# A change to a kernel

A Trainium2 kernel in raw Bass. Each change is traced through the code before it is run; then its result is given, and at the end why.

## The inputs

From the reference program:

~~~python
kernel_name = 'mk_gnn_ffn_d1_gnn_r8_6e23d5'
~~~

The reference program's inputs, by name, type and shape:

~~~text
x: float32 [6250, 256]
src: int32 [100000]
dst: int32 [100000]
edge_attr_256: float32 [100000, 256]
L0_gnn_W1: float32 [512, 256]
L0_gnn_b1: float32 [256]
L0_gnn_W2: float32 [256, 256]
L0_gnn_b2: float32 [256]
L0_gnn_W3: float32 [256, 256]
L0_gnn_b3: float32 [256]
L0_ffn_W_fx: float32 [256, 512]
L0_ffn_b_fx: float32 [512]
L0_ffn_W_x: float32 [256, 512]
L0_ffn_b_x: float32 [512]
L0_ffn_W_slice: float32 [64, 64]
L0_ffn_b_slice: float32 [64]
L0_ffn_W_q: float32 [64, 64]
L0_ffn_W_k: float32 [64, 64]
L0_ffn_W_v: float32 [64, 64]
L0_ffn_W_out: float32 [512, 256]
L0_ffn_b_out: float32 [256]
L0_ffn_temperature: float32 [1, 8, 1, 1]
~~~

## The kernel

This version passes the check below. Parts that the changes do not touch are left out, as marked.

~~~python
from contextlib import ExitStack
import concourse.bass as bass
from concourse import mybir
F32 = mybir.dt.float32
BF16 = mybir.dt.bfloat16
I32 = mybir.dt.int32
ALU = mybir.AluOpType
ACT = mybir.ActivationFunctionType
AX = mybir.AxisListType
P = 128
UNROLL = 4
WINDOW = 64
ROWS_PER_PART = 2
GROUP = P * ROWS_PER_PART
CHUNK_GROUPS = 4
CHUNK_PAIRS = CHUNK_GROUPS // 2
SUBTILES = CHUNK_GROUPS * ROWS_PER_PART
SUM_BANKS = (0, 1)
TURN_BANKS = (2, 3, 6, 7)
# ... lines 20 to 29 stand in the diff
        step(t, t % UNROLL, t // UNROLL)
    with eng.Fori(peel_front, peel_front + loop_trips) as i:
        for s in range(UNROLL):
            step(i * UNROLL + s, s, i)
    for t in range((peel_front + loop_trips) * UNROLL, total):
        step(t, t % UNROLL, t // UNROLL)
def build(nc, x, dst, edges, w1, b1, w2, b2, w3, b3, w_fx, b_fx, w_x, b_x, w_slice, b_slice,
          w_q, w_k, w_v, w_out, b_out, temperature, out):
    N, F = x.shape
    E = edges.shape[0]
    KF = F // P
    H = temperature.shape[1]
    D, G = w_slice.shape
    S = H * G
# ... lines 44 to 47 left out
    GROUPS = -(-E // GROUP)
    LAST_EDGES = E - (GROUPS - 1) * GROUP
    LAST_PARTS = LAST_EDGES // ROWS_PER_PART
    CHUNKS = -(-GROUPS // CHUNK_GROUPS)
    CHUNK_EDGES = CHUNK_GROUPS * GROUP
# ... lines 53 to 60 stand in the diff
    CLEAR_A = KF * AGG * 5 // 8
    SCALE = float(D) ** -0.5
    assert F == KF * P and P == 2 * G and D == G and S == 512 and AGG >= N + WINDOW
    assert LAST_EDGES % ROWS_PER_PART == 0 and 2 * EDGE_TRIPS == TILES - 1
    MLP_CHUNKS = (TILES - 1) // 4
    with ExitStack() as ctx:
        def sb(name, shape, dt=F32):
            return ctx.enter_context(nc.sbuf_tensor(name, shape, dt))
        def sem(name):
            return ctx.enter_context(nc.semaphore(name))
        x_sb = sb("x_sb", [P, TILES, F])
        big = sb("big", [P, KF * AGG + KF * NPAD])
        agg = big[:, 0:KF * AGG].rearrange("p (h n) -> p h n", h=KF)
# ... lines 74 to 83 stand in the diff
        h2_t = part(1024, 1024).rearrange("p (m n) -> p m n", m=KF)
        wfx_sb = part(2048, 1024).rearrange("p (k n) -> p k n", k=KF)
        wout_sb = part(3072, 1024).rearrange("p (j n) -> p j n", j=PAIRS)
        bout_bc = part(4096, 256)
        bfx_bc = part(4352, 256).rearrange("p (j c) -> p j c", j=PAIRS)
# ... lines 89 to 112 left out
        hot = side[:, 0:UNROLL * SUBTILES * WINDOW].rearrange("p (b t n) -> p b t n", b=UNROLL, t=SUBTILES)
        win_sb = side[:, 2048:3072].rearrange("p (b n) -> p b n", b=2)
# ... lines 115 to 131 left out
        bsl_bc = fold_mem[:, 132:196]
        temp_bc = fold_mem[:, 196:204]
        inv_temp = fold_mem[:, 204:212]
# ... lines 135 to 144 stand in the diff
        b1_sb = sb("b1_sb", [P, KF])
        b2_sb = sb("b2_sb", [P, KF])
        half = sb("half", [P, UNROLL])
        row_no = sb("row_no", [P, 1])
        row_ok = sb("row_ok", [P, 1])
# ... lines 150 to 157 left out
        mean2 = sb("mean2", [P, TILES])
        rstd2 = sb("rstd2", [P, TILES])
        carrier = sb("carrier", [P, 1])
        mx = sb("mx", [P, UNROLL, H])
# ... lines 162 to 172 stand in the diff
        edge_in = [sem(f"edge_in{s}") for s in range(UNROLL)]
        x_in = sem("x_in")
        x_tail_in = sem("x_tail_in")
        fold_in = sem("fold_in")
        mlp_in = sem("mlp_in")
# ... lines 178 to 181 left out
        dst_clear = sem("dst_clear")
# ... lines 183 to 185 left out
        agg_clear = sem("agg_clear")
        prep_v = sem("prep_v")
        prep_t = sem("prep_t")
        hot_ready = sem("hot_ready")
        win_psum = sem("win_psum")
        win_ready = sem("win_ready")
        sums_ready = sem("sums_ready")
        groups_added = sem("groups_added")
# ... lines 194 to 204 left out
        gen_e_in = sem("gen_e_in")
        gen_d_in = sem("gen_d_in")
        gen_v = sem("gen_v")
        gen_hot = sem("gen_hot")
        gen_sums = sem("gen_sums")
        gen_group = sem("gen_group")
# ... lines 211 to 249 left out
        y_out = [sem(f"y_out{q}") for q in range(2)]
        block = ctx.enter_context(nc.Block())
        def tiles_of(t0, n):
# ... lines 253 to 280 stand in the diff
                    sp.dma_start(ring[:, s, 0:TAIL_GROUPS - 1].rearrange("p g k f -> p g (k f)"),
                                 edges[e0:e1, :].rearrange("(g p k) f -> p g (k f)", p=P,
                                                           k=ROWS_PER_PART)).then_inc(edge_in[s], 16)
                    sp.dma_start(ring[0:LAST_PARTS, s, TAIL_GROUPS - 1].rearrange("p k f -> p (k f)"),
                                 edges[e1:E, :].rearrange("(p k) f -> p (k f)",
                                                          k=ROWS_PER_PART)).then_inc(edge_in[s], 16)
                if isinstance(c, int) and c == 0:
                    rest_of_dst()
                if isinstance(c, int) and c == 3:
                    sp.wait_ge(x_clear, 1)
                    sp.dma_start(x_sb[0:LAST_ROWS, TILES - 1, :], x[(TILES - 1) * P:N, :]).then_inc(x_tail_in, 16)
                if s == 0 and before(c, FULL_CHUNKS - 1):
                    if past(c, UNROLL):
                        sp.wait_ge(x_in, i * 16)
# ... lines 295 to 318 stand in the diff
            sp.dma_start(wx, w_x.rearrange("(k p) n -> p k n", p=P)).then_inc(fold_in, 16)
            sp.dma_start(bx_col, b_x.rearrange("(j p) -> p j", p=P), allow_slow_non_contiguous=True).then_inc(fold_in, 16)
            sp.dma_start(bsl_bc, b_slice.rearrange("(a g) -> a g", a=1).broadcast_to([P, G])).then_inc(fold_in, 16)
            sp.dma_start(temp_bc, temperature.rearrange("a h b c -> a (h b c)").broadcast_to([P, H])
# ... lines 323 to 328 left out
            sp.dma_start(bout_bc, b_out.rearrange("(a n) -> a n", a=1).broadcast_to([P, F])).then_inc(late_in, 16)
# ... lines 330 to 336 left out
            def store(t, s, i):
# ... lines 338 to 341 left out
                elif isinstance(t, int) and t == TILES - 1:
                    sp.wait_ge(y_ready, TILES)
                    sp.dma_start(out[t * P:N, :], o_sb[0:LAST_ROWS, s, :]).then_inc(y_out[0], 16)
            run_steps(sp, store, TILES, 0, MLP_CHUNKS)
            sp.wait_ge(y_out[0], 16 * (MLP_CHUNKS + 1))
            sp.wait_ge(y_out[1], 16 * MLP_CHUNKS)
# ... lines 348 to 354 stand in the diff
                               pattern=[[-1, P]], channel_multiplier=1).then_inc(consts, 1)
            pool.iota(iota_w[:, :], [[1, WINDOW]], base=0, channel_multiplier=0,
                      allow_small_or_imprecise_dtypes=True).then_inc(consts, 1)
# ... lines 358 to 365 left out
            pool.memset(big[:, CLEAR_A:KF * AGG], 0.0).then_inc(agg_clear, 1)
            pool.wait_ge(consts, 7)
            def rstd(mv, dest, n, ready, tiles_ready, step_sem, done, count):
                pool.wait_ge(ready, tiles_ready)
                pool.tensor_tensor(var_e[:, 0:n], mv, eps[:, 0:n], ALU.add).then_inc(step_sem, 1)
# ... lines 371 to 388 left out
            def add_b3(i, n):
                pool.tensor_tensor(tiles_of(i * 4, n), tiles_of(i * 4, n),
                                   b3_bc.unsqueeze(1).broadcast_to([P, n, F]), ALU.add).then_inc(xb3_ready, 1)
# ... lines 392 to 395 left out
            pool.wait_ge(h1x_ready, 2 * (EDGE_TRIPS + 1))
# ... lines 397 to 408 left out
            def soft_step(t, s, i):
                if before(t, TILES):
                    pool.wait_ge(max_ready, t + 1)
                    v = soft[:, s, :].rearrange("p (h g) -> p h g", h=H)
                    pool.tensor_tensor(v, v, mx[:, s, :].unsqueeze(2).broadcast_to([P, H, G]),
                                       ALU.subtract).then_inc(shifted, 1)
# ... lines 415 to 417 left out
                if past(t, 1) and before(t, TILES + 1):
                    pool.wait_ge(sw_ready, t)
                    pool.wait_ge(sw_summed, t)
                    pool.tensor_tensor(sw_sum, sw_sum, soft[:, (s - 1) % UNROLL, :], ALU.add).then_inc(sw_summed, 1)
# ... lines 422 to 428 left out
            def residual(t, s, i):
                if past(t, UNROLL):
                    pool.wait_ge(y_ready, t - UNROLL + 1)
                pool.tensor_tensor(xo[:, s, :], x_sb[:, bass.ds(t, 1), :].rearrange("p a f -> p (a f)"),
                                   bout_bc, ALU.add).then_inc(xo_ready, 1)
            run_steps(pool, residual, TILES, 1, MLP_CHUNKS - 1)
        @block.scalar
        def _(act):
            act.dma_start(w1a_sb[:, :, :], w1[0:F, :].rearrange("(k p) n -> p k n", p=P)).then_inc(mlp_in, 16)
            act.dma_start(b1_sb[:, :], b1.rearrange("(m p) -> p m", p=P), allow_slow_non_contiguous=True).then_inc(mlp_in, 16)
            act.dma_start(b2_sb[:, :], b2.rearrange("(m p) -> p m", p=P), allow_slow_non_contiguous=True).then_inc(mlp_in, 16)
            act.wait_ge(agg_clear, 1)
            act.activation(big[:, 0:CLEAR_A], zero[:, 0:1].broadcast_to([P, CLEAR_A]), ACT.Copy).then_inc(agg_clear, 1)
            act.wait_ge(mlp_in, 16 * 3)
# ... lines 443 to 447 left out
            def copy_ln_t(i, n, bank):
                act.wait_ge(ln_tp, i + 1)
                act.activation(ln_t[:, :, 0:n * P], ps[:, bank, :].rearrange("p (k c) -> p k c", k=KF)[:, :, 0:n * P],
                               ACT.Copy).then_inc(ln_t_ready, 1)
            def copy_h1x(i, n, m, bank):
# ... lines 453 to 461 stand in the diff
                    elif s == 1:
                        copy_ln_t(i - 1, 2, 4)
# ... lines 464 to 470 stand in the diff
            copy_ln_t(EDGE_TRIPS, 1, 7)
            copy_h1x(EDGE_TRIPS, 1, 0, 5)
            copy_h1x(EDGE_TRIPS, 1, 1, 6)
            def relus(i, cols, halves):
                act.wait_ge(h1_sum, i + 1)
                act.activation(h1_t[:, :, 0:cols], h1_t[:, :, 0:cols], ACT.Relu).then_inc(h1_ready, 1)
# ... lines 477 to 482 left out
            def copy_xn_t(t, b):
                act.wait_ge(tp_ready, t + 1)
                act.activation(xn_t[:, b], ps[:, 2 + b, 0:2 * P].rearrange("p (k n) -> p k n", k=KF),
                               ACT.Copy).then_inc(xn_t_ready, 1)
            def soft_step(t, s, i):
                if past(t, 3):
                    act.wait_ge(sw_tp, t - 2)
                    act.activation(sw_t[:, :, bass.ds((t - 3) * P, P)],
                                   ps[:, 6 + (s - 3) % 2, :].rearrange("p (j n) -> p j n", j=PAIRS),
                                   ACT.Copy).then_inc(sw_t_ready, 1)
# ... lines 493 to 503 left out
            act.activation(s_t[:, 1, :], ps[:, 5, :], ACT.Copy).then_inc(att_a, 1)
            act.wait_ge(att_clear, 2)
            act.wait_ge(att_p, 1)
            act.activation(q_t[0:D, :], ps[0:D, 0, :], ACT.Copy, scale=SCALE).then_inc(att_a, 1)
# ... lines 508 to 510 left out
            act.activation(vw, ps[:, 4:6, :].rearrange("p b (j f) -> p (b j) f", f=F), ACT.Copy).then_inc(att_a, 1)
            act.wait_ge(att_t, 6)
            act.activation(a_blk[G:2 * G, :, G:2 * G], ps[G:2 * G, 6, 0:PAIRS * G].rearrange("p (j g) -> p j g", j=PAIRS),
                           ACT.Copy).then_inc(att_a, 1)
            def stage_step(t, s, i):
# ... lines 516 to 519 left out
                act.activation(stage[:, s, :].rearrange("p (j n) -> p j n", j=PAIRS),
                               sw_t[:, :, bass.ds(t * P, P)], ACT.Copy).then_inc(staged, 1)
# ... lines 522 to 524 left out
        def _(dve):
            done = [0]
            def then(ins):
                ins.then_inc(prep_v, 1)
# ... lines 529 to 572 stand in the diff
                dve.bn_stats(bn6[:, a, :], x_sb[:, bass.ds(i * 2 + a, 1), :].rearrange("p a f -> p (a f)")
                             ).then_inc(bn_done, 1)
            def norm_sums(i, n):
                dve.wait_ge(bn_done, i * 2 + n)
# ... lines 577 to 596 stand in the diff
                    if s < 2:
                        norm_stats(i, s)
                    if s == 1:
                        norm_sums(i, 2)
                if isinstance(c, int) and c == FULL_CHUNKS - 2:
                    dve.wait_ge(x_tail_in, 16)
# ... lines 603 to 610 stand in the diff
                for n in range(512 // WINDOW):
                    dve.tensor_scalar(g_iota[:, n * WINDOW:(n + 1) * WINDOW], iota_w[:, :], float(n * WINDOW), None,
# ... lines 613 to 644 stand in the diff
                dve.tensor_tensor(h1_t[:, :, 0:cols], ps[:, 0:2, 0:cols], h1x[:, :, bass.ds(i * 4 * P, cols)],
                                  ALU.add).then_inc(h1_sum, 1)
            def residual(i, n):
                if past(i, 1):
# ... lines 649 to 651 left out
                rows = tiles_of(i * 4, n)
                dve.tensor_tensor(rows, rows, ps[:, 4:6, :].rearrange("p b (t f) -> p (b t) f", f=F)[:, 0:n, :],
                                  ALU.add).then_inc(x2_ready, 1)
# ... lines 655 to 664 left out
                dve.tensor_copy(mean2[:, bass.ds(i * 4, n)], mv4[:, 0:n, 0]).then_inc(mean2_ready, 1)
# ... lines 666 to 672 left out
            dve.wait_ge(h1x_ready, 2 * EDGE_TRIPS)
# ... lines 674 to 698 left out
            dve.wait_ge(h1x_ready, 2 * (EDGE_TRIPS + 1))
# ... lines 700 to 706 left out
            def soft_step(t, s, i):
# ... lines 708 to 713 left out
                if before(t, TILES):
# ... lines 715 to 718 left out
                    dve.tensor_tensor(soft[:, s, :], ps[:, s % 2, :], c_bc, ALU.add).then_inc(biased, 1)
                    dve.wait_ge(biased, t + 1)
                    dve.tensor_reduce(mx[:, s, :], heads(soft[:, s, :]), AX.X, ALU.max).then_inc(max_ready, 1)
                if past(t, 1):
                    r = (s - 1) % UNROLL
                    dve.wait_ge(exp_ready, t)
                    dve.tensor_reduce(sm[:, r, :], heads(soft[:, r, :]), AX.X, ALU.add).then_inc(total_ready, 1)
# ... lines 726 to 731 left out
                    dve.tensor_tensor(heads(soft[:, r, :]), heads(soft[:, r, :]),
                                      rc[:, r, :].unsqueeze(2).broadcast_to([P, H, G]), ALU.mult).then_inc(sw_ready, 1)
# ... lines 734 to 757 left out
            for hh in range(2):
                rows = slice(hh * G, (hh + 1) * G)
# ... lines 760 to 769 left out
            for hh in range(2):
                rows = slice(hh * D, (hh + 1) * D)
# ... lines 772 to 775 left out
            dve.tensor_reduce(att_mx[0:G, :], sp3, AX.X, ALU.max).then_inc(biased, 1)
# ... lines 777 to 793 left out
            def finish(t, s, i):
# ... lines 795 to 798 left out
                dve.tensor_tensor(o_sb[:, s, :], ps[:, s, 0:F], xo[:, s, :], ALU.add).then_inc(y_ready, 1)
            run_steps(dve, finish, TILES, 1, MLP_CHUNKS - 1)
        @block.tensor
        def _(pe):
            mm = nc.tensor.matmul
            tr = nc.tensor.transpose
            pe.wait_ge(consts, 7)
            def keep_busy(times, blocks, bank):
# ... lines 807 to 869 stand in the diff
                    for k in range(KF):
                        last = tr(ps[:, bank, k * 256 + a * P:k * 256 + (a + 1) * P], xn[:, a, k * P:(k + 1) * P],
                                  ident[:, :])
                last.then_inc(ln_tp, 1)
            def first_layer_x(i, n, m, bank=5):
                if m == 0:
                    pe.wait_ge(ln_t_ready, i + 1)
                for k in range(KF):
# ... lines 878 to 903 stand in the diff
                    for k in range(KF):
                        last = mm(ps[:, m, 0:cols], lhsT=w1b_sb[:, k, m * P:(m + 1) * P],
                                  rhs=agg[:, k, bass.ds(i * 4 * P, cols)], start=(k == 0), stop=(k == KF - 1))
# ... lines 907 to 1040 left out
            def project(t, s, i):
# ... lines 1042 to 1044 left out
                for j in range(PAIRS):
                    if isinstance(t, int) and t == 0 and j % 2 == 0:
                        pe.wait_ge(att_v, 18 + j // 2)
                    rows = stage[:, s, j * P:(j + 1) * P] if past(t, UNROLL) else sw_t[:, j, t * P:(t + 1) * P]
# ... lines 1049 to 1066 left out
~~~

## The check

Each version is built for the chip and then run in the instruction-level simulator with its race detector on. The run must end, and the outputs must be finite and agree with the reference within bounds. A version can fail by a data race, a semaphore race, a deadlock, NaN or inf, wrong values, a read of memory that it has not written, or a refusal by the build. The simulator fills memory that was never written with NaN and refuses most reads of bytes that still belong to an earlier tile.

## Change 1, to the kernel above

~~~diff
--- before.py
+++ after.py
@@ -20,10 +20,31 @@
 EPS_LN = 1e-5
 EPS_NORM = 1e-5
 CREDIT = 16
+WHOLE = 40
+PAIRED = 84
 def past(t, n):
     return not isinstance(t, int) or t >= n
 def before(t, n):
     return not isinstance(t, int) or t < n
+def sums_ahead(c, groups):
+    if isinstance(c, int):
+        return 2 * min(c, PAIRED) + CHUNK_GROUPS * max(0, c - PAIRED)
+    return c * 2 if groups == 2 else c * CHUNK_GROUPS - 2 * PAIRED
+def run_chunks(eng, step, peel_front, last_trip, total, apart=False):
+    for t in range(peel_front * UNROLL):
+        step(t, t % UNROLL, t // UNROLL, 1 if apart else 2)
+    loops = [(peel_front, WHOLE // UNROLL, 1), (WHOLE // UNROLL, PAIRED // UNROLL, 2)]
+    for lo, hi, groups in loops if apart else [(peel_front, PAIRED // UNROLL, 2)]:
+        with eng.Fori(lo, hi) as i:
+            for s in range(UNROLL):
+                step(i * UNROLL + s, s, i, groups)
+    for t in range(PAIRED, PAIRED + UNROLL):
+        step(t, t % UNROLL, t // UNROLL, CHUNK_GROUPS)
+    with eng.Fori(PAIRED // UNROLL + 1, last_trip) as i:
+        for s in range(UNROLL):
+            step(i * UNROLL + s, s, i, CHUNK_GROUPS)
+    for t in range(last_trip * UNROLL, total):
+        step(t, t % UNROLL, t // UNROLL, CHUNK_GROUPS)
 def run_steps(eng, step, total, peel_front, loop_trips):
     first = peel_front * UNROLL
     for t in range(first):
@@ -53,8 +74,9 @@
     FULL_CHUNKS = E // CHUNK_EDGES
     TAIL_GROUPS = GROUPS - FULL_CHUNKS * CHUNK_GROUPS
     EDGE_TRIPS = FULL_CHUNKS // UNROLL
-    GTILES = -(-GROUPS // P)
-    FULL_GTILES = GROUPS // P
+    PAIRED_TRIPS = PAIRED // UNROLL
+    FEW = CHUNKS - PAIRED
+    ALL_SUMS = 2 * PAIRED + CHUNK_GROUPS * (FULL_CHUNKS - PAIRED) + TAIL_GROUPS
     WIDE = 488
     WIDES = -(-(N + WINDOW) // WIDE)
     AGG = WIDE * WIDES
@@ -74,10 +96,11 @@
         h1x = big[:, KF * AGG:].rearrange("p (h n) -> p h n", h=KF)
         sw_t = big[:, 0:PAIRS * NPAD].rearrange("p (j n) -> p j n", j=PAIRS)
         tmp = big[:, KF * AGG:]
-        rel_g = tmp[:, 1024:2048].rearrange("p (t e) -> p t e", t=GTILES)
-        dst_i = tmp[:, 5000:6024].bitcast(I32).rearrange("p (t e) -> p t e", t=GTILES)
+        rel_one, rel_two, rel_few = [tmp[:, 1024 * n:1024 * (n + 1)] for n in (1, 2, 3)]
+        dst_one, dst_two, dst_few = [tmp[:, 2872 + 1024 * n:2872 + 1024 * (n + 1)].bitcast(I32) for n in (1, 2, 7)]
         ring_mem = sb("ring_mem", [P, UNROLL * CHUNK_GROUPS * ROWS_PER_PART * F])
         ring = ring_mem[:, :].rearrange("p (s g k f) -> p s g k f", s=UNROLL, g=CHUNK_GROUPS, k=ROWS_PER_PART)
+        ring8 = ring_mem[:, :].rearrange("p (s t f) -> p s t f", s=UNROLL, t=SUBTILES)
         def part(start, size):
             return ring_mem[:, start:start + size]
         h1_t = part(0, 1024).rearrange("p (m n) -> p m n", m=KF)
@@ -135,10 +158,11 @@
         ident = sb("ident", [P, P])
         ones = sb("ones", [P, 1])
         iota_w = sb("iota_w", [P, WINDOW])
-        rel = sb("rel", [P, CHUNKS * CHUNK_GROUPS, ROWS_PER_PART])
+        rel = sb("rel", [P, CHUNKS, SUBTILES])
         base_i = xn[:, 2:4, :].rearrange("p b f -> p (b f)").bitcast(I32)
-        base_col = sb("base_col", [P, GTILES])
-        far_col = sb("far_col", [P, GTILES])
+        base_col = sb("base_col", [P, 7])
+        base_one, base_two, base_few = base_col[0:WHOLE, 0:1], base_col[0:PAIRED - WHOLE, 1:3], base_col[0:FEW, 3:7]
+        far_col = sb("far_col", [P, 1])
         far_one = sb("far_one", [P, 1])
         zero = sb("zero", [P, 1])
         far_i = sb("far_i", [1, 2], I32)
@@ -162,11 +186,11 @@
         sm = sb("sm", [P, UNROLL, H])
         rc = sb("rc", [P, UNROLL, H])
         g_iota = part(2048, 512)
-        g_hot = part(2560, 1024).rearrange("p (k n) -> p k n", k=ROWS_PER_PART)
-        g_dst = part(3600, 2).bitcast(I32)
-        g_abs = part(3604, 2)
-        g_cov = part(3608, 2)
-        g_win = part(3612, 2)
+        g_hot = part(2560, 2048).rearrange("p (k n) -> p k n", k=UNROLL)
+        g_dst = part(4608, SUBTILES).bitcast(I32)
+        g_abs = part(4616, SUBTILES)
+        g_cov = part(4624, SUBTILES)
+        g_win = part(4632, SUBTILES)
         ps = ctx.enter_context(nc.psum_tensor("ps", [P, 8, 512], F32))
         dst_in = sem("dst_in")
         dst0_in = sem("dst0_in")
@@ -253,28 +277,31 @@
             return x_sb[:, bass.ds(t0, n), :]
         @block.sync
         def _(sp):
-            full = FULL_GTILES * P * GROUP
-            tile_edges = P * GROUP
-            sp.dma_start(dst_i[:, 0, :], dst[0:tile_edges].rearrange("(p e) -> p e", e=GROUP)).then_inc(dst0_in, 16)
+            def chunk_rows(c, groups):
+                rows = edges[bass.ds(c * CHUNK_EDGES, CHUNK_EDGES), :]
+                return rows.rearrange("(g p k) f -> p g (k f)", g=groups, p=P) if groups > 1 else rows.rearrange(
+                    "(p k) f -> p (k f)", p=P)
+            def slot(s, groups):
+                to = ring8[:, s].rearrange("p t f -> p (t f)")
+                return to.rearrange("p (g x) -> p g x", g=groups) if groups > 1 else to
+            sp.dma_start(dst_one[0:WHOLE, :], dst[0:WHOLE * CHUNK_EDGES].rearrange("(c e) -> c e", e=CHUNK_EDGES)
+                         ).then_inc(dst0_in, 16)
             def rest_of_dst():
-                sp.dma_start(dst_i[:, 1:FULL_GTILES, :],
-                             dst[tile_edges:full].rearrange("(t p e) -> p t e", p=P, e=GROUP)).then_inc(dst_in, 16)
+                sp.dma_start(dst_two[0:PAIRED - WHOLE, :], dst[WHOLE * CHUNK_EDGES:PAIRED * CHUNK_EDGES].rearrange(
+                    "(c e) -> c e", e=CHUNK_EDGES)).then_inc(dst_in, 16)
+                sp.dma_start(dst_few[0:FEW - 1, :], dst[PAIRED * CHUNK_EDGES:FULL_CHUNKS * CHUNK_EDGES].rearrange(
+                    "(c e) -> c e", e=CHUNK_EDGES)).then_inc(dst_in, 16)
+                row = dst.rearrange("(a e) -> a e", a=1)
+                tail = E - FULL_CHUNKS * CHUNK_EDGES
                 sp.wait_ge(dst_clear, 1)
-                whole = GROUPS - 1 - FULL_GTILES * P
-                sp.dma_start(dst_i[0:whole, FULL_GTILES, :],
-                             dst[full:full + whole * GROUP].rearrange("(p e) -> p e", e=GROUP)).then_inc(dst_in, 16)
-                row = dst.rearrange("(a e) -> a e", a=1)
-                sp.dma_start(dst_i[whole:whole + 1, FULL_GTILES, 0:LAST_EDGES],
-                             row[:, E - LAST_EDGES:E]).then_inc(dst_in, 16)
-                sp.dma_start(dst_i[whole:whole + 1, FULL_GTILES, LAST_EDGES:GROUP],
-                             row[:, E - (GROUP - LAST_EDGES):E]).then_inc(dst_in, 16)
-            def chunk(c, s, i):
+                sp.dma_start(dst_few[FEW - 1:FEW, 0:tail], row[:, E - tail:E]).then_inc(dst_in, 16)
+                sp.dma_start(dst_few[FEW - 1:FEW, tail:TAIL_GROUPS * GROUP],
+                             row[:, E - (TAIL_GROUPS * GROUP - tail):E]).then_inc(dst_in, 16)
+            def chunk(c, s, i, groups):
                 if past(c, UNROLL):
                     sp.wait_ge(win_psum, c - UNROLL + 1)
                 if before(c, FULL_CHUNKS):
-                    sp.dma_start(ring[:, s].rearrange("p g k f -> p g (k f)"),
-                                 edges[bass.ds(c * CHUNK_EDGES, CHUNK_EDGES), :].rearrange(
-                                     "(g p k) f -> p g (k f)", p=P, k=ROWS_PER_PART)).then_inc(edge_in[s], 16)
+                    sp.dma_start(slot(s, groups), chunk_rows(c, groups)).then_inc(edge_in[s], 16)
                 else:
                     e0 = FULL_CHUNKS * CHUNK_EDGES
                     e1 = (GROUPS - 1) * GROUP
@@ -295,24 +322,44 @@
                     sp.dma_start(tiles_of(i * 2, 2),
                                  x[bass.ds(i * (2 * P), 2 * P), :].rearrange("(t p) f -> p t f", p=P)
                                  ).then_inc(x_in, 16)
-            run_steps(sp, chunk, CHUNKS, 1, EDGE_TRIPS - 1)
+            run_chunks(sp, chunk, 1, EDGE_TRIPS, CHUNKS, apart=True)
             sp.wait_ge(win_psum, (FULL_CHUNKS // UNROLL) * UNROLL)
             sp.dma_start(w2_sb, w2.rearrange("(k p) n -> p k n", p=P)).then_inc(w23_in, 16)
             sp.dma_start(w3_sb, w3.rearrange("(k p) n -> p k n", p=P)).then_inc(w23_in, 16)
             sp.dma_start(w1b_sb, w1[F:2 * F, :].rearrange("(k p) n -> p k n", p=P)).then_inc(w1b_in, 16)
             sp.wait_ge(edges_done, 1)
             far = sp.value_load(far_i[0:1, 0:1], min_val=0, max_val=1)
-            def reload(g, parts):
-                sp.wait_ge(gen_group, g + 1)
-                rows = bass.ds(g * GROUP, parts * ROWS_PER_PART)
-                sp.dma_start(ring[0:parts, 0, 0].rearrange("p k f -> p (k f)"),
-                             edges[rows, :].rearrange("(p k) f -> p (k f)", k=ROWS_PER_PART)).then_inc(gen_e_in, 16)
-                sp.dma_start(g_dst[0:parts, :],
-                             dst[rows].rearrange("(p k) -> p k", k=ROWS_PER_PART)).then_inc(gen_d_in, 16)
+            def reload(c, groups):
+                sp.wait_ge(gen_group, c + 1)
+                sp.dma_start(slot(0, groups), chunk_rows(c, groups)).then_inc(gen_e_in, 16)
+                ids = dst[bass.ds(c * CHUNK_EDGES, CHUNK_EDGES)]
+                if groups > 1:
+                    sp.dma_start(g_dst.rearrange("p (g k) -> p g k", g=groups),
+                                 ids.rearrange("(g p k) -> p g k", g=groups, p=P)).then_inc(gen_d_in, 16)
+                else:
+                    sp.dma_start(g_dst, ids.rearrange("(p k) -> p k", p=P)).then_inc(gen_d_in, 16)
+            def reload_last():
+                e0 = FULL_CHUNKS * CHUNK_EDGES
+                e1 = (GROUPS - 1) * GROUP
+                n = (TAIL_GROUPS - 1) * ROWS_PER_PART
+                sp.wait_ge(gen_group, FULL_CHUNKS + 1)
+                sp.dma_start(ring[:, 0, 0:TAIL_GROUPS - 1].rearrange("p g k f -> p g (k f)"),
+                             edges[e0:e1, :].rearrange("(g p k) f -> p g (k f)", p=P, k=ROWS_PER_PART)
+                             ).then_inc(gen_e_in, 16)
+                sp.dma_start(ring[0:LAST_PARTS, 0, TAIL_GROUPS - 1].rearrange("p k f -> p (k f)"),
+                             edges[e1:E, :].rearrange("(p k) f -> p (k f)", k=ROWS_PER_PART)).then_inc(gen_e_in, 16)
+                sp.dma_start(g_dst[:, 0:n].rearrange("p (g k) -> p g k", k=ROWS_PER_PART),
+                             dst[e0:e1].rearrange("(g p k) -> p g k", p=P, k=ROWS_PER_PART)).then_inc(gen_d_in, 16)
+                sp.dma_start(g_dst[0:LAST_PARTS, n:n + ROWS_PER_PART],
+                             dst[e1:E].rearrange("(p k) -> p k", k=ROWS_PER_PART)).then_inc(gen_d_in, 16)
             with sp.If(far > 0):
-                with sp.Fori(0, GROUPS - 1) as g:
-                    reload(g, P)
-                reload(GROUPS - 1, LAST_PARTS)
+                with sp.Fori(0, WHOLE) as c:
+                    reload(c, 1)
+                with sp.Fori(WHOLE, PAIRED) as c:
+                    reload(c, 2)
+                with sp.Fori(PAIRED, FULL_CHUNKS) as c:
+                    reload(c, CHUNK_GROUPS)
+                reload_last()
             sp.wait_ge(edges_done, 2)
             sp.dma_start(b3_bc, b3.rearrange("(a n) -> a n", a=1).broadcast_to([P, F])).then_inc(b3_in, 16)
             sp.wait_ge(h1x_ready, 2 * (EDGE_TRIPS + 1))
@@ -348,7 +395,7 @@
         @block.gpsimd
         def _(pool):
             pool.memset(zero[:, :], 0.0).then_inc(agg_clear, 1)
-            pool.memset(dst_i[:, FULL_GTILES, :], 0).then_inc(dst_clear, 1)
+            pool.memset(dst_few[0:FEW, TAIL_GROUPS * GROUP:CHUNK_EDGES], 0).then_inc(dst_clear, 1)
             pool.memset(ident[:, :], 0.0).then_inc(consts, 1)
             pool.wait_ge(consts, 1)
             pool.affine_select(out=ident[:, :], in_=ident[:, :], compare_op=ALU.not_equal, fill=1.0, base=0,
@@ -453,9 +500,10 @@
                 act.wait_ge(h1x_psum, i * 2 + (m + 1))
                 act.activation(h1x[:, m, bass.ds(i * 2 * P, n * P)], ps[:, bank, m * 256:m * 256 + n * P],
                                ACT.Identity, bias=b1_sb[:, m:m + 1]).then_inc(h1x_ready, 1)
-            def evacuate(c, s, i):
+            def evacuate(c, s, i, groups):
+                cols = groups // 2 * F
                 act.wait_ge(win_psum, c + 1)
-                act.activation(win_sb[:, s % 2, :], ps[:, SUM_BANKS[s % 2], :], ACT.Copy).then_inc(win_ready, 1)
+                act.activation(win_sb[:, s % 2, 0:cols], ps[:, SUM_BANKS[s % 2], 0:cols], ACT.Copy).then_inc(win_ready, 1)
                 if past(c, UNROLL):
                     if s == 0:
                         norm_rows(i - 1, 2)
@@ -464,7 +512,7 @@
                     elif s == 3:
                         copy_h1x(i - 1, 2, 0, 5)
                         copy_h1x(i - 1, 2, 1, 4)
-            run_steps(act, evacuate, CHUNKS, 1, EDGE_TRIPS - 1)
+            run_chunks(act, evacuate, 1, EDGE_TRIPS, CHUNKS)
             norm_rows(EDGE_TRIPS, 1)
             copy_h1x(EDGE_TRIPS - 1, 2, 0, 5)
             copy_h1x(EDGE_TRIPS - 1, 2, 1, 4)
@@ -529,44 +577,52 @@
                 done[0] += 1
                 return done[0]
             def one_hot(c, b):
-                where = rel[:, bass.ds(c * CHUNK_GROUPS, CHUNK_GROUPS), :].rearrange("p g k -> p (g k)")
+                where = rel[:, bass.ds(c, 1), :].rearrange("p c t -> p (c t)")
                 shape = [P, SUBTILES, WINDOW]
                 dve.tensor_tensor(hot[:, b], iota_w[:, :].unsqueeze(1).broadcast_to(shape),
                                   where.unsqueeze(2).broadcast_to(shape), ALU.is_equal).then_inc(hot_ready, 1)
-            def relative(t0, n):
-                dve.wait_ge(prep_v, then(dve.tensor_reduce(base_col[:, t0:t0 + n], dst_i[:, t0:t0 + n, :], AX.X, ALU.min)))
-                dve.wait_ge(prep_v, then(dve.tensor_scalar(base_col[:, t0:t0 + n], base_col[:, t0:t0 + n], 0.0, float(N),
-                                                           ALU.max, ALU.min)))
-                for t in range(t0, t0 + n):
-                    made = then(dve.tensor_scalar(rel_g[:, t, :], dst_i[:, t, :], base_col[:, t:t + 1], None,
-                                                  ALU.subtract))
+            def relative(rows, base, ids, to):
+                n = base.shape[1]
+                of = ids[0:rows, :].rearrange("c (g e) -> c g e", g=n)
+                dve.wait_ge(prep_v, then(dve.tensor_reduce(base, of, AX.X, ALU.min)))
+                dve.wait_ge(prep_v, then(dve.tensor_scalar(base, base, 0.0, float(N), ALU.max, ALU.min)))
+                for g in range(n):
+                    made = then(dve.tensor_scalar(to[0:rows, :].rearrange("c (g e) -> c g e", g=n)[:, g, :], of[:, g, :],
+                                                  base[:, g:g + 1], None, ALU.subtract))
                 return made
-            def into_table(t0, n):
-                for k in range(ROWS_PER_PART):
-                    for t in range(t0, t0 + n):
-                        cols = min(P, CHUNKS * CHUNK_GROUPS - t * P)
-                        made = then(dve.tensor_copy(rel[:, t * P:t * P + cols, k], ps[:, 6 + k, t * P:t * P + cols]))
-                dve.wait_ge(prep_v, made)
+            def into_table(c0, n, bank):
+                return then(dve.tensor_copy(rel[:, c0:c0 + n, :],
+                                            ps[:, bank, 0:SUBTILES * n].rearrange("p (t c) -> p c t", c=n)))
             dve.wait_ge(dst0_in, 16)
-            relative(0, 1)
+            relative(WHOLE, base_one, dst_one, rel_one)
             dve.wait_ge(prep_t, 1)
-            into_table(0, 1)
+            dve.wait_ge(prep_v, into_table(0, WHOLE, 6))
             for c in range(3):
                 one_hot(c, c)
-            dve.wait_ge(dst_in, 16 * 4)
-            dve.wait_ge(prep_v, relative(1, GTILES - 1))
-            dve.wait_ge(prep_v, then(dve.tensor_reduce(far_col[:, :], rel_g, AX.X, ALU.max)))
-            then(dve.tensor_reduce(far_one[:, :], far_col[:, :], AX.X, ALU.max))
-            dve.wait_ge(prep_t, 2)
-            into_table(1, GTILES - 1)
-            dve.wait_ge(agg_clear, 3)
             dve.wait_ge(consts, 7)
             dve.tensor_scalar(row_ok[:, :], row_no[:, :], float(LAST_ROWS), None, ALU.is_lt).then_inc(groups_added, CREDIT)
-            dve.wait_ge(prep_t, 3)
-            then(dve.tensor_copy(base_i[0:1, :], ps[0:1, 5, :]))
-            dve.wait_ge(prep_v, then(dve.tensor_reduce(far_col[0:1, 0:1], ps[0:1, 4, 0:P], AX.X, ALU.max)))
-            table = then(dve.tensor_scalar(far_i[0:1, 0:1], far_col[0:1, 0:1], float(WINDOW), None, ALU.is_ge))
-            dve.wait_ge(prep_v, table)
+            bases_one = then(dve.tensor_copy(base_i[0:1, 0:2 * WHOLE].rearrange("a (c g) -> a c g", g=2),
+                                             ps[0:1, 7, 0:WHOLE].unsqueeze(2).broadcast_to([1, WHOLE, 2])))
+            dve.wait_ge(dst_in, 16 * 4)
+            relative(PAIRED - WHOLE, base_two, dst_two, rel_two)
+            relative(FEW, base_few, dst_few, rel_few)
+            dve.wait_ge(agg_clear, 3)
+            dve.wait_ge(prep_v, bases_one)
+            def rest_of_table():
+                dve.wait_ge(prep_t, 2)
+                into_table(WHOLE, PAIRED - WHOLE, 4)
+                into_table(PAIRED, FEW, 5)
+                then(dve.tensor_copy(base_i[0:1, 2 * WHOLE:2 * PAIRED].rearrange("a (c g) -> a c g", g=2),
+                                     ps[0:1, 5, 128:128 + 2 * (PAIRED - WHOLE)].rearrange("a (g c) -> a c g", g=2)))
+                made = then(dve.tensor_copy(
+                    base_i[0:1, 2 * PAIRED:2 * PAIRED + CHUNK_GROUPS * FEW].rearrange("a (c g) -> a c g", g=CHUNK_GROUPS),
+                    ps[0:1, 5, 256:256 + CHUNK_GROUPS * FEW].rearrange("a (g c) -> a c g", g=CHUNK_GROUPS)))
+                dve.wait_ge(prep_v, made)
+                then(dve.tensor_reduce(far_one[:, :], rel[:, :, :].rearrange("p c t -> p (c t)"), AX.X, ALU.max))
+            def far_flag():
+                dve.wait_ge(prep_t, 3)
+                dve.wait_ge(prep_v, then(dve.tensor_reduce(far_col[0:1, 0:1], ps[0:1, 5, 0:P], AX.X, ALU.max)))
+                then(dve.tensor_scalar(far_i[0:1, 0:1], far_col[0:1, 0:1], float(WINDOW), None, ALU.is_ge))
             base_regs = [dve.alloc_register(f"base{n}") for n in range(UNROLL * CHUNK_GROUPS)]
             base_of = [None] * len(base_regs)
             def norm_stats(i, a):
@@ -577,20 +633,25 @@
                 dve.tensor_copy(carrier[:, :], bn6[:, 0, 0:1])
                 for a in range(n):
                     dve.bn_aggr(mv1[:, a, :], bn6[:, a, :]).then_inc(mv1_ready, 1)
-            def chunk(c, s, i):
+            def chunk(c, s, i, groups):
+                if isinstance(c, int) and c == UNROLL:
+                    rest_of_table()
                 dve.wait_ge(sums_ready, c + 1)
                 if before(c, CHUNKS - 3):
                     one_hot(c + 3, (s + 3) % UNROLL)
                 if s == 0:
-                    dve.load(base_regs, base_i[0:1, bass.ds(i * (UNROLL * CHUNK_GROUPS), UNROLL * CHUNK_GROUPS)])
-                    for n, r in enumerate(base_regs):
+                    n_regs = min(UNROLL, CHUNKS - c) * groups if isinstance(c, int) else UNROLL * groups
+                    dve.load(base_regs[0:n_regs], base_i[0:1, bass.ds(sums_ahead(c, groups), n_regs)])
+                    for n, r in enumerate(base_regs[0:n_regs]):
                         base_of[n] = dve.snap(r, min_val=0, max_val=N)
-                for g in range(CHUNK_GROUPS if before(c, FULL_CHUNKS) else TAIL_GROUPS):
-                    dve.wait_ge(groups_added, c * CHUNK_GROUPS + (CREDIT + g))
-                    win = agg[:, :, bass.ds(base_of[s * CHUNK_GROUPS + g], WINDOW)]
+                for g in range(groups if before(c, FULL_CHUNKS) else TAIL_GROUPS):
+                    dve.wait_ge(groups_added, sums_ahead(c, groups) + (CREDIT + g))
+                    win = agg[:, :, bass.ds(base_of[s * groups + g], WINDOW)]
                     pair = ps[:, TURN_BANKS[s], (g // 2) * F:(g // 2 + 1) * F].rearrange("p (h n) -> p h n", h=KF)
                     dve.tensor_tensor(win, win, pair[:, :, (g % 2) * WINDOW:(g % 2 + 1) * WINDOW],
                                       ALU.add).then_inc(groups_added, 1)
+                if isinstance(c, int) and c == UNROLL + 1:
+                    far_flag()
                 if before(c, FULL_CHUNKS - 1):
                     if s == 0:
                         dve.wait_ge(x_in, i * 16 + 16)
@@ -603,8 +664,8 @@
                     norm_stats(EDGE_TRIPS, 0)
                     dve.wait_ge(rstd1_ready, EDGE_TRIPS)
                     norm_sums(EDGE_TRIPS, 1)
-            run_steps(dve, chunk, CHUNKS, 0, EDGE_TRIPS - 1)
-            dve.wait_ge(groups_added, CREDIT + GROUPS)
+            run_chunks(dve, chunk, 2, EDGE_TRIPS - 1, CHUNKS)
+            dve.wait_ge(groups_added, CREDIT + ALL_SUMS)
             dve.drain().then_inc(edges_done, 1)
             far = dve.value_load(far_i[0:1, 0:1], min_val=0, max_val=1)
             with dve.If(far > 0):
@@ -613,32 +674,33 @@
                                       ALU.add).then_inc(gen_v, 1)
                 dve.wait_ge(gen_v, 8)
                 dve.drain().then_inc(gen_group, 1)
-                PER_GROUP = 3 + WIDES
-                def far_group(g, parts):
-                    step = g * PER_GROUP + 8
-                    dve.wait_ge(gen_d_in, g * 16 + 16)
-                    dve.tensor_copy(g_abs[0:parts, :], g_dst[0:parts, :]).then_inc(gen_v, 1)
-                    dve.tensor_scalar(g_cov[0:parts, :], rel[0:parts, bass.ds(g, 1), :].rearrange("p g k -> p (g k)"),
+                PER_CHUNK = 3 + 2 * WIDES
+                def far_chunk(c, steps):
+                    ahead = c * PER_CHUNK + 8
+                    dve.wait_ge(gen_d_in, c * 16 + (16 if len(steps[1]) == UNROLL else 32))
+                    dve.tensor_copy(g_abs, g_dst).then_inc(gen_v, 1)
+                    dve.tensor_scalar(g_cov, rel[:, bass.ds(c, 1), :].rearrange("p c t -> p (c t)"),
                                       float(WINDOW), float(4 * AGG), ALU.is_lt, ALU.mult).then_inc(gen_v, 1)
-                    dve.wait_ge(gen_v, step + 2)
-                    dve.tensor_tensor(g_abs[0:parts, :], g_abs[0:parts, :], g_cov[0:parts, :], ALU.add).then_inc(gen_v, 1)
-                    for w in range(WIDES):
-                        dve.wait_ge(gen_v, step + (3 + w))
-                        dve.tensor_scalar(g_win[0:parts, :], g_abs[0:parts, :], float(w * WIDE), None,
-                                          ALU.subtract).then_inc(gen_v, 1)
-                        dve.wait_ge(gen_v, step + (4 + w))
-                        for k in range(ROWS_PER_PART):
-                            dve.tensor_scalar(g_hot[0:parts, k, :], g_iota[0:parts, :], g_win[0:parts, k:k + 1], None,
-                                              ALU.is_equal).then_inc(gen_hot, 1)
-                        dve.wait_ge(gen_sums, g * WIDES + (w + 1))
-                        view = agg[:, :, w * WIDE:(w + 1) * WIDE]
-                        last = dve.tensor_tensor(view, view, ps[:, 0:2, 0:WIDE], ALU.add)
-                        last.then_inc(groups_added, 1)
-                        dve.wait_ge(groups_added, g * WIDES + (CREDIT + GROUPS + w + 1))
+                    dve.wait_ge(gen_v, ahead + 2)
+                    dve.tensor_tensor(g_abs, g_abs, g_cov, ALU.add).then_inc(gen_v, 1)
+                    for half_of, tiles in enumerate(steps):
+                        for w in range(WIDES):
+                            turn = half_of * WIDES + w
+                            dve.wait_ge(gen_v, ahead + (3 + turn))
+                            dve.tensor_scalar(g_win, g_abs, float(w * WIDE), None, ALU.subtract).then_inc(gen_v, 1)
+                            dve.wait_ge(gen_v, ahead + (4 + turn))
+                            for t in tiles:
+                                dve.tensor_scalar(g_hot[:, t % UNROLL, :], g_iota, g_win[:, t:t + 1], None,
+                                                  ALU.is_equal).then_inc(gen_hot, 1)
+                            dve.wait_ge(gen_sums, c * (2 * WIDES) + (turn + 1))
+                            view = agg[:, :, w * WIDE:(w + 1) * WIDE]
+                            last = dve.tensor_tensor(view, view, ps[:, 0:2, 0:WIDE], ALU.add)
+                            last.then_inc(groups_added, 1)
+                            dve.wait_ge(groups_added, c * (2 * WIDES) + (CREDIT + ALL_SUMS + turn + 1))
                     dve.memset(g_cov, 0.0).then_inc(gen_group, 1)
-                with dve.Fori(0, GROUPS - 1) as g:
-                    far_group(g, P)
-                far_group(GROUPS - 1, LAST_PARTS)
+                with dve.Fori(0, FULL_CHUNKS) as c:
+                    far_chunk(c, [range(0, UNROLL), range(UNROLL, SUBTILES)])
+                far_chunk(FULL_CHUNKS, [range(0, UNROLL), range(UNROLL, UNROLL + ROWS_PER_PART)])
             dve.drain().then_inc(edges_done, 1)
             def add_h1(i, cols):
                 dve.wait_ge(l1_psum, i + 1)
@@ -807,63 +869,76 @@
                 for _ in range(times):
                     mm(ps[:, bank, 0:blocks * P].rearrange("p (a n) -> p a n", n=P), lhsT=ident[:, :],
                        rhs=ident[:, :].unsqueeze(1).broadcast_to([P, blocks, P]), start=True, stop=True)
-            def into_columns(t0, n):
-                for k in range(ROWS_PER_PART):
-                    for t in range(t0, t0 + n):
-                        src = rel_g[:, t, :].rearrange("p (e k) -> p k e", k=ROWS_PER_PART)[:, k, :]
-                        last = tr(ps[:, 6 + k, t * P:(t + 1) * P], src, ident[:, :])
-                last.then_inc(prep_t, 1)
+            def into_columns(rows, groups, of, bank):
+                by_tile = of[0:rows, :].rearrange("c (g p k) -> c g k p", g=groups, p=P)
+                for t in range(SUBTILES):
+                    per = SUBTILES // groups
+                    last = tr(ps[:, bank, t * rows:(t + 1) * rows], by_tile[:, t // per, t % per, :],
+                              ident[0:rows, 0:rows])
+                return last
+            def base_row(rows, base, bank, col):
+                for g in range(base.shape[1]):
+                    tr(ps[0:1, bank, col + g * rows:col + (g + 1) * rows], base[:, g:g + 1], ident[0:rows, 0:rows])
             def rest_of_table():
-                pe.wait_ge(prep_v, 10)
-                into_columns(1, GTILES - 1)
-                for t in range(GTILES):
-                    tr(ps[0:1, 5, t * P:(t + 1) * P], base_col[:, t:t + 1], ident[:, :])
-                pe.wait_ge(prep_v, 12)
-                tr(ps[0:1, 4, 0:P], far_one[:, 0:1], ident[:, :]).then_inc(prep_t, 1)
+                pe.wait_ge(prep_v, 15)
+                base_row(PAIRED - WHOLE, base_two, 5, 128)
+                base_row(FEW, base_few, 5, 256)
+                into_columns(PAIRED - WHOLE, 2, rel_two, 4)
+                into_columns(FEW, CHUNK_GROUPS, rel_few, 5).then_inc(prep_t, 1)
+            def far_row():
+                tr(ps[0:1, 5, 0:P], far_one[:, 0:1], ident[:, :]).then_inc(prep_t, 1)
             keep_busy(2, 4, 3)
             pe.wait_ge(prep_v, 3)
-            into_columns(0, 1)
-            def window_sums(c, s, i):
+            base_row(WHOLE, base_one, 7, 0)
+            into_columns(WHOLE, 1, rel_one, 6).then_inc(prep_t, 1)
+            def window_sums(c, s, i, groups):
                 pe.wait_ge(hot_ready, c + 1)
                 pe.wait_ge(edge_in[s], i * 16 + (16 if before(c, FULL_CHUNKS) else 32))
-                groups = CHUNK_GROUPS if before(c, FULL_CHUNKS) else TAIL_GROUPS
-                for pair in range(CHUNK_PAIRS):
-                    for k in range(ROWS_PER_PART):
+                per = SUBTILES // groups
+                present = groups if before(c, FULL_CHUNKS) else TAIL_GROUPS
+                for pair in range(groups // 2):
+                    for k in range(per):
                         for side_of in range(2):
                             g = pair * 2 + side_of
-                            if g >= groups:
+                            if g >= present:
                                 continue
-                            parts = P if before(c, FULL_CHUNKS) or g < groups - 1 else LAST_PARTS
+                            parts = P if before(c, FULL_CHUNKS) or g < present - 1 else LAST_PARTS
+                            t = g * per + k
                             last = mm(ps[side_of * WINDOW:(side_of + 1) * WINDOW, SUM_BANKS[s % 2],
                                          pair * F:(pair + 1) * F],
-                                      lhsT=hot[0:parts, s, g * ROWS_PER_PART + k, :], rhs=ring[0:parts, s, g, k, :],
-                                      start=(k == 0), stop=(k == ROWS_PER_PART - 1))
+                                      lhsT=hot[0:parts, s, t, :], rhs=ring8[0:parts, s, t, :],
+                                      start=(k == 0), stop=(k == per - 1))
                 last.then_inc(win_psum, 1)
-            def turn(c, s):
+            def turn(c, s, groups):
                 pe.wait_ge(win_ready, c + 1)
-                pe.wait_ge(groups_added, c * CHUNK_GROUPS + (CREDIT - (UNROLL - 1) * CHUNK_GROUPS))
-                for pair in range(CHUNK_PAIRS):
+                behind = sums_ahead(c - 3, groups) if past(c, 3) else -2 * (3 - c)
+                pe.wait_ge(groups_added, behind + CREDIT)
+                for pair in range(groups // 2):
                     for h in range(KF):
                         cols = slice(pair * F + h * P, pair * F + (h + 1) * P)
                         last = tr(ps[:, TURN_BANKS[s], cols], win_sb[:, s % 2, cols], ident[:, :])
                 last.then_inc(sums_ready, 1)
-            def chunk(c, s, i):
-                window_sums(c, s, i)
-                if isinstance(c, int) and c == 0:
-                    rest_of_table()
+            def chunk(c, s, i, groups):
+                window_sums(c, s, i, groups)
                 if s % 2 == 0:
                     return
                 if past(c, UNROLL):
                     if isinstance(c, int) and c == UNROLL + 1:
+                        pe.wait_ge(prep_v, 20)
+                        pe.wait_ge(mlp_in, 16 * 3)
+                    if isinstance(c, int) and c == UNROLL + 3:
                         pe.wait_ge(prep_v, 21)
-                        pe.wait_ge(mlp_in, 16 * 3)
                     if s == 1:
                         ln_transposes(i - 1, 2)
                     else:
                         first_layer_x(i - 1, 2, 0)
                         first_layer_x(i - 1, 2, 1, bank=4)
-                turn(c - 1, s - 1)
-                turn(c, s)
+                turn(c - 1, s - 1, groups)
+                turn(c, s, groups)
+                if isinstance(c, int) and c == 3:
+                    rest_of_table()
+                if isinstance(c, int) and c == UNROLL + 1:
+                    far_row()
             def ln_transposes(i, n, bank=4):
                 pe.wait_ge(xn1_ready, i * 2 + n)
                 for a in range(n):
@@ -878,26 +953,30 @@
                     last = mm(ps[:, bank, m * 256:m * 256 + n * P], lhsT=w1a_sb[:, k, m * P:(m + 1) * P],
                               rhs=ln_t[:, k, 0:n * P], start=(k == 0), stop=(k == KF - 1))
                 last.then_inc(h1x_psum, 1)
-            run_steps(pe, chunk, CHUNKS, 1, EDGE_TRIPS - 1)
+            run_chunks(pe, chunk, 2, EDGE_TRIPS, CHUNKS)
             first_layer_x(EDGE_TRIPS - 1, 2, 0)
             first_layer_x(EDGE_TRIPS - 1, 2, 1, bank=4)
-            pe.wait_ge(groups_added, CREDIT + (CHUNKS - 2) * CHUNK_GROUPS)
+            pe.wait_ge(groups_added, CREDIT + sums_ahead(CHUNKS - 2, CHUNK_GROUPS))
             ln_transposes(EDGE_TRIPS, 1, bank=7)
             pe.wait_ge(edges_done, 1)
             far = pe.value_load(far_i[0:1, 0:1], min_val=0, max_val=1)
-            def far_group(g, parts):
-                pe.wait_ge(gen_e_in, g * 16 + 16)
-                for w in range(WIDES):
-                    pe.wait_ge(gen_hot, g * (2 * WIDES) + (2 * w + 2))
-                    for h in range(KF):
-                        for k in range(ROWS_PER_PART):
-                            last = mm(ps[:, h, 0:WIDE], lhsT=ring[0:parts, 0, 0, k, h * P:(h + 1) * P],
-                                      rhs=g_hot[0:parts, k, 0:WIDE], start=(k == 0), stop=(k == ROWS_PER_PART - 1))
-                    last.then_inc(gen_sums, 1)
+            def far_chunk(c, steps):
+                for half_of, tiles in enumerate(steps):
+                    parts = P if len(tiles) == UNROLL else LAST_PARTS
+                    pe.wait_ge(gen_e_in, c * 16 + (16 if len(steps[1]) == UNROLL else 32))
+                    for w in range(WIDES):
+                        made = half_of * WIDES * UNROLL + (w + 1) * len(tiles)
+                        pe.wait_ge(gen_hot, c * (2 * WIDES * UNROLL) + made)
+                        for h in range(KF):
+                            for t in tiles:
+                                last = mm(ps[:, h, 0:WIDE], lhsT=ring8[0:parts, 0, t, h * P:(h + 1) * P],
+                                          rhs=g_hot[0:parts, t % UNROLL, 0:WIDE], start=(t == tiles[0]),
+                                          stop=(t == tiles[-1]))
+                        last.then_inc(gen_sums, 1)
             with pe.If(far > 0):
-                with pe.Fori(0, GROUPS - 1) as g:
-                    far_group(g, P)
-                far_group(GROUPS - 1, LAST_PARTS)
+                with pe.Fori(0, FULL_CHUNKS) as c:
+                    far_chunk(c, [range(0, UNROLL), range(UNROLL, SUBTILES)])
+                far_chunk(FULL_CHUNKS, [range(0, UNROLL), range(UNROLL, UNROLL + ROWS_PER_PART)])
             pe.wait_ge(edges_done, 2)
             def layer1(i, cols):
                 for m in range(KF):
~~~

### Trace

1. Hunks in order.
- Helpers: `WHOLE`/`PAIRED`, `sums_ahead` and `run_chunks` give chunks 1, 2 or 4 window groups.
- Staging: `rel_one/two/few` and `dst_one/two/few` are carved from `tmp`, which aliases `h1x`. `ring8` is a new view.
- Tables: `rel` becomes [P, CHUNKS, 8], `base_col` [P, 7], and `far_col` shrinks.
- Far buffers: `g_hot`, `g_dst`, `g_abs`, `g_cov` and `g_win` grow.
- SP: new dst loads on `dst0_in`/`dst_in`, chunk loads by layout, new reloads.
- Pool: the `dst_clear` memset now targets `dst_few`.
- ACT: `evacuate` copies only the live columns.
- DVE: new table building, base registers and far path.
- PE: new transposes into banks 4 to 7, window sums, turns and far path.

2. Sizes. GTILES was 4 (1024 columns over 256). The tail's far steps use `range(UNROLL, UNROLL + ROWS_PER_PART)`, six subtiles, so TAIL_GROUPS is 3 and TAIL_GROUPS*GROUP is 768. CHUNK_EDGES is 4*256 = 1024. GTILES = 4 bounds GROUPS to 385..512, so CHUNKS is 97..128 and FEW is 13..44. Bank 5 holds `8*FEW` columns from 0 next to bases at 128, which needs FEW at most 16; CHUNKS = 98 would give FEW = 14 and 112 columns. What follows needs only FEW above 1.

3. Do the staging ranges collide? `rel_few` is `tmp[3072:4096]`, `dst_one` is `tmp[3896:4920]`, so 200 columns overlap. `dst_one` is last read by the subtract in `relative(WHOLE, ...)`, the third `prep_v`. DVE then passes `dve.wait_ge(prep_t, 1)`, which PE raises after `pe.wait_ge(prep_v, 3)`. The DMA into `dst_one` finished before `dve.wait_ge(dst0_in, 16)`. `rel_few` is written later on DVE, so the overlap is ordered. `dst_two` is [4920:5944] and `dst_few` [10040:11064], clear of the rest.

4. Who writes `dst_few`, and in what order? Pool's second instruction is `pool.memset(dst_few[0:FEW, TAIL_GROUPS * GROUP:CHUNK_EDGES], 0).then_inc(dst_clear, 1)`: partitions 0..FEW-1, columns 768..1023. In the old code the memset covered `dst_i[:, FULL_GTILES, :]`, and the DMA issued before the wait covered only tiles 1 to FULL_GTILES-1, so the two were disjoint.

SP in the new code runs: the load into `dst_one`; `chunk(0, 0, 0, 1)`, where `past(c, UNROLL)` is false and no wait is made; the ring DMA; then `rest_of_dst()`. Inside it the order is:
- DMA to `dst_two[0:PAIRED - WHOLE, :]`;
- DMA to `dst_few[0:FEW - 1, :]`, all 1024 columns;
- only then `sp.wait_ge(dst_clear, 1)`;
- DMAs to row FEW-1, columns 0..767.

The second DMA writes partitions 0..FEW-2, columns 768..1023, which the memset writes too. With FEW = 14 that is 13 partitions by 256 words.

5. Does anything else order those two writes? Before this DMA SP has executed no wait: the lines from the start of the SP block through `rest_of_dst()` are all printed, and chunk 0's path contains none. Pool has none before its memset either. The Trainium skill's overview says the engines are independent processors that synchronise only through semaphores, so earliness of the Pool instruction orders nothing. The `dst_clear` wait protects only the last row's DMAs, and those write columns below 768, which the memset does not touch. So the wait stands behind the one transfer that needed it. This is an unordered write against write on SBUF. If the memset landed late, real destination ids of the first FEW-1 four-group chunks' fourth group would become 0.

6. Could the later join hide it? `dve.wait_ge(dst_in, 16 * 4)` gathers all four DMAs, and the third and fourth follow `dst_clear`, so the DVE reads come after both writers. That orders readers only. The two writers remain unordered.

7. `prep_v` counts, for a possible hang. `relative` one: 1..3; `into_table`: 4; `bases_one`: 5; two adds 2+2, to 9; few adds 2+4, to 15. PE's `pe.wait_ge(prep_v, 15)` matches. `rest_of_table` adds two tables, two base copies and the far reduce: 20. `far_flag`'s reduce is 21, its compare 22. PE waits 20 at c = 5 and 21 at c = 7, both produced. DVE's `prep_t` 2 comes after PE's turn(3), whose `groups_added` threshold is CREDIT+0; 3 comes after turn(5), threshold 16+4 = 20. No cycle.

8. Can turn(3) overwrite bank 7 before `bases_one` reads it, given that `row_ok` posts CREDIT first? `window_sums(3)` needs `hot_ready` 4, made by `one_hot(3)` in DVE chunk 0, issued after `dve.wait_ge(prep_v, bases_one)`. It cannot. Bank 6 is safe because the first one-hots follow the waited `into_table`.

9. Loop arithmetic. `sums_ahead` gives 2c through chunk 84, then 4c-168: 168 at 84, 172 at 85. In the paired Fori, `turn` uses 2(c-3). At c = 84 the integer path gives 162; at the following loop's c = 88, `sums_ahead(85)` symbolic is 172, which agrees. Base registers load 8 per trip of 2-group chunks and 16 per trip of 4-group chunks. Both one-group and two-group input layouts use two window sums, and `bases_one` duplicates each base accordingly. One-hot at c+3 first needs `rel` row 40 at c = 37, far after `rest_of_table` at 4.

10. `evacuate` copies 256 columns for two groups, and `turn` reads only `pair` 0, columns 0..255; for four groups both use 512. No unwritten read there. At FEW up to 16, `into_columns` fits beside the base rows in bank 5; that is not proved here.

11. Weighing. The `dst_few` bulk DMA against Pool's `dst_clear` memset is unordered in every schedule and is met in the first microseconds. It is a conflict a race detector should report whichever write lands last, before any value is compared. No build refusal or earlier hang was found. The forecast is a data race.

Verdict before the run: it fails with a data race (chance of passing: 4 in 100).

### Result

The version failed with a data race.

~~~text
RaceCondition: Single-core race (core 0)
WRITE(big) without proper synchronization with prior op WRITE(big) which is Pool instruction #6, but this WRITE is only synchronized with Pool instructions through #4. The current op is SDMA packets on HWDGE queue of SP (qSPDynamicHW) engines 0,1,2,3,4,5,6,7,8,9,10,11,12 (#3 on engine 0).
Prior Instruction I-431 :  PL Memset out=[dt.int32@big_set+23496:[[25232, 14], [1, 256]]] mode=Const constant=0  update:S[dst_clear]++1
Current Instruction I-55 :  SP DMACopy out=[dt.int32@big_set+22728:[[25232, 13], [1, 1024]]] in=[dt.int32@dst_in_set+86016:[[1024, 13], [1, 1024]]] queue=qSPDynamicHW mode=Copy oob_is_err=True cce_op=AluOpType.bypass single_packet=False ant_dge_precooked=True  update:S[dst_in]+=16
~~~

## Trying a fix

Steps 4 and 5 found this. I-431 is Pool's `dst_clear` memset (14 partitions by 256); I-55 is SP's 13-partition `dst_few` load. Waiting before that load orders it. Narrowing the memset instead would start it at partition 13. No other printed `dst_few` transfer precedes the wait.

~~~diff
--- before.py
+++ after.py
@@ -290,9 +290,9 @@
                 sp.dma_start(dst_two[0:PAIRED - WHOLE, :], dst[WHOLE * CHUNK_EDGES:PAIRED * CHUNK_EDGES].rearrange(
                     "(c e) -> c e", e=CHUNK_EDGES)).then_inc(dst_in, 16)
+                sp.wait_ge(dst_clear, 1)
                 sp.dma_start(dst_few[0:FEW - 1, :], dst[PAIRED * CHUNK_EDGES:FULL_CHUNKS * CHUNK_EDGES].rearrange(
                     "(c e) -> c e", e=CHUNK_EDGES)).then_inc(dst_in, 16)
                 row = dst.rearrange("(a e) -> a e", a=1)
                 tail = E - FULL_CHUNKS * CHUNK_EDGES
-                sp.wait_ge(dst_clear, 1)
                 sp.dma_start(dst_few[FEW - 1:FEW, 0:tail], row[:, E - tail:E]).then_inc(dst_in, 16)
                 sp.dma_start(dst_few[FEW - 1:FEW, tail:TAIL_GROUPS * GROUP],
~~~

The wait now precedes every write to `dst_few`, so real ids land after the zeros. Pool's memset waits on nothing from SP, so no cycle arises, and all semaphore counts stay the same. With FEW = 14, bank 5 holds 112 columns below the base rows at 128. The remaining risk is a later fault in the new tables, loops or left-out lines that this early race hid; the printed counts agree. Chance of passing: 86 in 100.

The patched version passed the check.

The pass confirms that the moved wait orders the bulk `dst_few` load behind the memset and introduces no deadlock in the simulator; the patched version was not run on a chip. It cures the fault and gives up only the freedom of that load to run beside the memset. The forecast says "every write to `dst_few`"; the memset is itself such a write, so it should say every DMA write.

## Why change 1 failed

The Trainium skill's architecture overview decides the case: engines run independently and synchronise only through semaphores, and unsynchronised access to the same memory is a hazard. Before the change, the DMAs into `dst_i` ahead of the wait filled tile 0, which step 4 leaves out, and tiles `1:FULL_GTILES`, and the memset cleared tile `FULL_GTILES`. On a chip a late memset would zero real ids of the fourth group in 13 chunks. That loss was not run, and is unlikely if the memset runs early.

The trace in hindsight. The forecast was right, and by the right cause. Steps 4 and 5 decided it, and step 6 correctly saw that the `dst_in` join orders only readers.

The message settles the size left open in step 2: FEW is 14, so `8*FEW` is 112 and fits below column 128 of bank 5, which closes the doubt in step 10. The patched version's pass agrees with steps 3 and 7 to 9 in the simulator, and no second fault appeared. Pool's memset is second in the printed code but "#6" in the message; how the message counts is not shown.

To carry over. When a change moves a cleared region or widens a DMA, recompute the overlap of the clear with every DMA into that buffer, and check that a wait, direct or by way of another engine, orders the clear before the first overlapping DMA on each issuing queue, and not merely before the later ones.
